# A change to a kernel

A Trainium2 kernel in Tile for eight cores. Each change is traced through the code before it is run; then its result is given, and at the end why.

## The inputs

From the reference program:

~~~python
kernel_name = 'mk_prb_d1_jaxref_r2_206248'
_drawn_inputs = setup_float32
def setup_float32(seed: int=0):
    np.random.seed(seed)
    _w = jnp.asarray
    def _L0_attn_setup():
        import jax, jax.numpy as jnp
        import numpy as np
        B, L, E, H = (4, 2048, 512, 16)
        D = E // H
        EPS = 0.0001
        key = jax.random.key(0)
        k1, k2, k3 = jax.random.split(key, 3)
        x = jax.random.normal(k1, (B, L, E), dtype=jnp.float32)
        W_qkv = jax.random.normal(k2, (E, 3 * E), dtype=jnp.float32) * (1.0 / np.sqrt(E))
        b_qkv = jnp.zeros((3 * E,), dtype=jnp.float32)
        W_out = jax.random.normal(k3, (E, E), dtype=jnp.float32) * (1.0 / np.sqrt(E))
        b_out = jnp.zeros((E,), dtype=jnp.float32)
        return {'x': x, 'W_qkv': W_qkv, 'b_qkv': b_qkv, 'W_out': W_out, 'b_out': b_out}
    _L0_attn_in = _L0_attn_setup()
    def _L0_ffn_setup():
        import jax, jax.numpy as jnp
        import numpy as np
        N_EXPERT_CAPACITY = 2
        key = jax.random.key(0)
        k1, k2, k3, k4 = jax.random.split(key, 4)
        B, S, D, E, F = (8, 512, 512, 8, 1024)
        x = jax.random.normal(k1, (B, S, D), dtype=jnp.float32)
        choice_w = jax.random.uniform(k2, (E, D), dtype=jnp.float32, minval=-1.0, maxval=1.0) * (1.0 / np.sqrt(D))
        w1 = jax.random.uniform(k3, (E, D, F), dtype=jnp.float32, minval=-1.0, maxval=1.0) * (1.0 / np.sqrt(D))
        w2 = jax.random.uniform(k4, (E, F, D), dtype=jnp.float32, minval=-1.0, maxval=1.0) * (1.0 / np.sqrt(F))
        return {'x': x, 'choice_w': choice_w, 'w1': w1, 'w2': w2}
    _L0_ffn_in = _L0_ffn_setup()
    _d = {'L0_attn_x': _L0_attn_in['x'], 'L0_attn_W_qkv': _L0_attn_in['W_qkv'], 'L0_attn_b_qkv': _L0_attn_in['b_qkv'], 'L0_attn_W_out': _L0_attn_in['W_out'], 'L0_attn_b_out': _L0_attn_in['b_out'], 'L0_ffn_choice_w': _L0_ffn_in['choice_w'], 'L0_ffn_w1': _L0_ffn_in['w1'], 'L0_ffn_w2': _L0_ffn_in['w2']}
    _x0 = _d['L0_attn_x']
    _d['L0_attn_x'] = jax.random.normal(jax.random.fold_in(jax.random.key(0), 1), (2, 4096, 512), dtype=_x0.dtype)
    del _x0
    return _d
def setup_float32(seed=0):
    import zlib
    import numpy as np
    out = dict(_drawn_inputs(seed))
    spreads = {'L0_attn_b_qkv': (0.0, 0.1), 'L0_attn_b_out': (0.0, 0.1)}
    factors = {}
    for name, (base, spread) in spreads.items():
        noise = np.random.default_rng([zlib.crc32(name.encode()), seed]).standard_normal(out[name].shape)
        drawn = base * np.exp(spread * noise) if base else spread * noise
        out[name] = jnp.asarray(drawn.astype(out[name].dtype))
    for name, factor in factors.items():
        out[name] = (out[name] * factor).astype(out[name].dtype)
    return out
def setup_inputs():
    return {k: jnp.asarray(v).astype(jnp.bfloat16) for k, v in setup_float32(0).items()}
~~~

## The kernel

This version passes the check below. Parts that the changes do not touch are left out, as marked.

~~~python
import numpy as np
from concourse import mybir, bass
from concourse.libnrt import (
    PhysicalAddress,
    get_dma_mask_from_physical,
    logical_to_physical_core_id,
)
BF = mybir.dt.bfloat16
F32 = mybir.dt.float32
I32 = mybir.dt.int32
ALU = mybir.AluOpType
ACTF = mybir.ActivationFunctionType
AX = mybir.AxisListType
SYNC_DEP = mybir.DependencyInfo(mybir.DependencyClass.Sync, mybir.DependencyReason.DATA)
ORDER_DEP = mybir.DependencyInfo(mybir.DependencyClass.NoSync, mybir.DependencyReason.DATA)
POOL = mybir.EngineType.Pool
SP = mybir.EngineType.SP
DVE = mybir.EngineType.DVE
ACT = mybir.EngineType.Activation
DRAM = bass.MemoryType.DRAM
PSUM = bass.MemoryType.PSUM
L = 4096
E = 512
F = 1024
KTOP = 1024
LN_EPS = 1e-5
ATT_EPS = 1e-4
NT = 8
STEPS = [(0, 2, 2), (2, 2, 6), (4, 2, 10), (6, 1, 13), (7, 1, 16)]
GROUP = [list(range(8))]
D_ROWS = L + 256
EDGES = (768, 1536)
LATE = {7: EDGES[0], 6: EDGES[1] + 128}
CUT = 2
def _row(t, q):
    row = (512 * t + 128 * q) ^ 3840
    return row + 128 * sum(row >= e for e in EDGES)
def _units(first, end):
    return [(h // 2, 2 * (h % 2) + i) for h in range(first, end) for i in range(2)]
def _shares(units, b):
    cores = [1, 2, 3] if b == 0 else [0, 1, 2, 3]
    pieces = [(t, q, 128 // CUT * i) for t, q in units for i in range(CUT)]
    room = {c: -(-len(pieces) // len(cores)) for c in cores}
    who = {}
    for own in (True, False):
        for pc in pieces:
            if pc in who:
                continue
            c = pc[1] if own else max(room, key=lambda k: room[k])
            if room.get(c, 0) > 0:
                who[pc] = c
                room[c] -= 1
    return [(*pc, who[pc]) for pc in pieces]
def input_shard_spec():
    return {
        "L0_attn_x": ("core_a", None, None),
        "L0_ffn_w1": (("core_b", "hbm"), None, None),
        "L0_ffn_w2": (("core_b", "hbm"), None, None),
    }
def _pa(logical, arm):
    ph = logical_to_physical_core_id(logical, arm.node_id_4, trn_type="TRN2")
    return PhysicalAddress.from_phys(ph, node_id=arm.node_id_4)
def _consts(nc):
# ... lines 64 to 75 left out
    jt = np.stack([np.tile(j * float(8 ** (6 - i)), 2) for i in range(7)])
    c["jtab"] = np.ascontiguousarray(np.broadcast_to(jt.reshape(1, 98), (128, 98))).astype(np.float32)
    pos = np.arange(L, dtype=np.float64)
    ang = np.pi / 2 * pos / L
    tok = (512 * np.arange(8)[None, :, None] + 128 * np.arange(4)[:, None, None] + p[None, None, :])
    tp = np.stack([np.cos(ang)[tok], np.sin(ang)[tok]], 1)
    c["tcol"] = np.ascontiguousarray(tp.transpose(0, 3, 1, 2).reshape(4 * 128, 16)).astype(np.float32)
    return c
def kernel(tc, ins, outs):
    nc = tc.nc
    x = ins["L0_attn_x"]
    wqkv = ins["L0_attn_W_qkv"]
    bqkv = ins["L0_attn_b_qkv"]
    wout = ins["L0_attn_W_out"]
    bout = ins["L0_attn_b_out"]
# ... lines 91 to 95 left out
    ct = {k: nc.inline_tensor(v, name="cst_" + k) for k, v in consts.items()}
# ... lines 97 to 100 left out
    with ExitStack() as es:
        cp = es.enter_context(tc.tile_pool(name="const", bufs=1))
        big = es.enter_context(tc.tile_pool(name="big", bufs=1))
        wk = es.enter_context(tc.tile_pool(name="work", bufs=2))
        sm = es.enter_context(tc.tile_pool(name="small", bufs=2))
        pm = es.enter_context(tc.tile_pool(name="pmm", bufs=3, space=PSUM))
        pt = es.enter_context(tc.tile_pool(name="ptr", bufs=2, space=PSUM))
        ps = es.enter_context(tc.tile_pool(name="psm", bufs=3, space=PSUM))
        dr = es.enter_context(tc.tile_pool(name="dram", bufs=1, space=DRAM))
        xt = big.tile([128, NT, E], BF, name="xt")
        xv = x.rearrange("b (t r) d -> (b r) t d", t=NT)
        cb = cp.tile([128, 704], BF, name="cb")
        cwr = cp.tile([8, E], BF, name="cwr")
        wqkv_s = big.tile([128, 4, 3 * E], BF, name="wqkv_s")
        jtab = cp.tile([128, 98], F32, name="jtab")
# ... lines 116 to 126 left out
        ones = cp.tile([128, 128], BF, name="ones")
        nc.gpsimd.memset(ones[:], 1.0)
        mhalf = cp.tile([128, 8], F32, name="mhalf")
        nc.gpsimd.memset(mhalf[:], -0.5)
        wq_r = wqkv.rearrange("(k p) f -> p k f", p=128)
        nc.sync.dma_start(out=wqkv_s[:, :, E : 3 * E], in_=wq_r[:, :, E : 3 * E])
        brow = cp.tile([1, E], BF, name="brow")
        nc.sync.dma_start(out=brow[:], in_=bqkv[E : 2 * E].rearrange("(o f) -> o f", o=1))
        tcol = cp.tile([128, 2, 8], F32, name="tcol")
        nc.sync.dma_start(
            out=tcol[:].rearrange("p a n -> p (a n)"), in_=ct["tcol"][bass.ds(q * 128, 128), :]
        )
        bq = cp.tile([128, 4], BF, name="bq")
        bqf = cp.tile([128, 4], F32, name="bqf")
        bv = cp.tile([128, 4, 32], BF, name="bv")
        bo = cp.tile([128, E], BF, name="bo")
        wout_s = big.tile([128, 4, E], BF, name="wout_s")
        w1s = big.tile([128, 2, 4, F], BF, name="w1s")
        w2s = big.tile([128, 2, 8, E], BF, name="w2s")
        D = dr.tile([D_ROWS, E], BF, name="D")
        stg = big.tile([128, 2, 8, E], BF, name="stg")
        zero = cp.tile([128, E], BF, name="zero")
        def held(gate, o, i):
            d = nc.sync.dma_start(out=o, in_=i)
            tc.add_manual_dep(d.ins, gate.ins.name, SYNC_DEP, reason="keep the queues free before")
            return d
# ... lines 153 to 155 left out
        with nc.allow_non_contiguous_dma(reason="512 bias elements"):
# ... lines 157 to 160 left out
        def loads_late(gate):
# ... lines 162 to 173 left out
            for e in range(2):
                for h in range(2):
                    if e == 1:
                        parts.append((w1s[:, 1, 2 * h : 2 * h + 2], w1r[1][:, 2 * h : 2 * h + 2]))
                for h in range(2):
                    parts.append((w2s[:, e, 4 * h : 4 * h + 4], w2r[e][:, 4 * h : 4 * h + 4]))
            for z in range(8):
                parts.append((Dz[z], zero[:].unsqueeze(1).to_broadcast([128, 4, E])))
            parts.append(
                (D[L:D_ROWS].rearrange("(p r) d -> p r d", p=128), zero[:].unsqueeze(1).to_broadcast([128, 2, E]))
            )
            chain = [gate, gate]
            for o, i in parts:
                chain.append(held(chain[-2], o, i))
        warm = pm.tile([128, E], F32, name="pmm")
        hot = wk.tile([128, E], BF, name="xg", bufs=8)
        nc.gpsimd.memset(hot[:], 0.0)
        for _ in range(20):
            nc.tensor.matmul(warm[:], lhsT=ones[:], rhs=hot[:], start=True, stop=True)
        cwt = cp.tile([128, 4, 8], BF, name="cwt")
        pcw = pt.tile([128, 4, 128], BF, name="ptr")
        for k in range(4):
            nc.tensor.transpose(pcw[:, k, 0:8], cwr[:, 128 * k : 128 * k + 128], ident[0:8, 0:8])
        xnT = big.tile([128, 4, NT, 128], BF, name="xnT")
        plog = ps.tile([128, NT, 8], F32, name="psm")
        MR = big.tile([128, 2, NT], F32, name="MR")
        mv = big.tile([128, NT, 2], F32, name="mv")
        nmr = big.tile([128, NT], F32, name="nmr")
        V2 = big.tile([128, 4, 2 * NT], F32, name="V2")
        V = big.tile([128, 4, NT * 2], F32, name="V")
        P2 = big.tile([128, 4, NT, 2], F32, name="P2")
# ... lines 205 to 208 left out
        ) as cc:
            def push(part_for, dst, sem):
                for arm in tc.SwitchCoreId([POOL], n=256):
                    r = arm.logical % 8
# ... lines 213 to 225 left out
            st6 = [sm.tile([128, 6], F32, name="st6", bufs=4) for _ in range(4)]
            def rstd(tp):
                t2 = slice(2 * tp, 2 * tp + 2)
                v = sm.tile([128, 2], F32, name="veps")
                nc.gpsimd.tensor_scalar(v[:], mv[:, t2, 1], LN_EPS, None, op0=ALU.add)
                nc.gpsimd.tensor_tensor(MR[:, 1, t2], v[:], mhalf[:, 0:2], op=ALU.pow)
                if tp < 2:
                    nc.gpsimd.tensor_tensor(nmr[:, t2], mv[:, t2, 0], MR[:, 1, t2], op=ALU.mult)
                    nc.gpsimd.tensor_scalar(nmr[:, t2], nmr[:, t2], -1.0, None, op0=ALU.mult)
# ... lines 235 to 244 left out
            def norm(t):
                xn[t] = wk.tile([128, E], BF, name="xn", bufs=3)
# ... lines 247 to 254 left out
                pp[t] = pt.tile([128, 4, 128], BF, name="ptr")
                for k in range(4):
                    nc.tensor.transpose(pp[t][:, k, :], xn[t][:, 128 * k : 128 * k + 128], ident[:])
            def evac(t):
                if t in (3, 5, 7):
                    nc.vector.tensor_copy(xnT[:, :, t, :], pp[t][:])
                else:
                    nc.scalar.copy(xnT[:, :, t, :], pp[t][:])
                for k in range(4):
                    nc.tensor.matmul(
                        plog[:, t, :], lhsT=xnT[:, k, t, :], rhs=cwt[:, k, :], start=k == 0, stop=k == 3
                    )
# ... lines 267 to 284 left out
            lmax = sm.tile([128, NT], F32, name="lmax")
            nc.vector.tensor_reduce(lmax[:], plog[:], axis=AX.X, op=ALU.max)
            lg = sm.tile([128, NT, 8], F32, name="lg")
# ... lines 288 to 290 left out
            ex = sm.tile([128, NT, 8], F32, name="ex")
            nc.scalar.activation(ex[:], lg[:], ACTF.Exp)
            den = sm.tile([128, NT], F32, name="den")
            nc.vector.tensor_reduce(den[:], ex[:], axis=AX.X, op=ALU.add)
            rden = sm.tile([128, NT], F32, name="rden")
# ... lines 296 to 303 left out
            thr = sm.tile([128, 2, 8], F32, name="thr")
# ... lines 305 to 307 left out
            iotaT = big.tile([128, 128, 32], BF, name="iotaT")
            cc.wait_inc(cc.sems[0], 16, acquire=[V2[:]])
            cc.wait_inc(cc.sems[1], 16, acquire=[V[:]])
        ki = big.tile([128, 4, NT * 2], I32, name="ki")
        gate0 = nc.vector.tensor_single_scalar(ki[:], V[:].bitcast(I32), 9, op=ALU.logical_shift_right)
        loads_late(gate0)
        nc.gpsimd.tensor_copy(bqf[:], bq[:])
        for z in range(4):
# ... lines 316 to 319 left out
            tc.add_manual_dep(g.ins, gate0.ins.name, SYNC_DEP, reason="not ahead of the exchange")
        key = big.tile([128, 2, 8, 4], F32, name="key")
# ... lines 322 to 325 left out
        for i in range(7):
            cmp = sm.tile([128, 2, 7, 32], BF, name="cmp")
# ... lines 328 to 333 left out
            cnt = sm.tile([128, 2, 7], BF, name="cnt")
            with nc.allow_low_precision(reason="counts up to 32 are exact in bf16"):
                nc.vector.tensor_reduce(cnt[:], cmp[:], axis=AX.X, op=ALU.add)
            pc = ps.tile([128, 2, 7], F32, name="psm")
# ... lines 338 to 344 left out
            g8 = sm.tile([128, 2, 8], F32, name="g8")
# ... lines 346 to 349 left out
            lo = sm.tile([128, 2], F32, name="lo")
            nc.vector.tensor_reduce(lo[:], g8[:], axis=AX.X, op=ALU.max)
            if i < 6:
                thr = sm.tile([128, 2, 8], F32, name="thr")
                nc.vector.tensor_tensor(
                    thr[:, :, 1:8],
                    jtab[:, 14 * i + 14 : 14 * i + 28].rearrange("p (e j) -> p e j", e=2),
                    lo[:].unsqueeze(2).to_broadcast([128, 2, 7]),
                    op=ALU.add,
                )
                nc.vector.tensor_copy(thr[:, :, 0:1], lo[:].unsqueeze(2))
        def pick(rows, other, dst, end, op):
            keep = sm.tile([128, 2, 1], F32, name="keep")
            nc.gpsimd.tensor_scalar(keep[:], rows, float(end), None, op0=op)
            dist = sm.tile([128, 2, 1], F32, name="dist")
            oth = other.unsqueeze(1).to_broadcast([128, 2, 1])
            nc.gpsimd.tensor_tensor(dist[:], rows, oth, op=ALU.subtract)
            nc.gpsimd.tensor_tensor(dist[:], dist[:], keep[:], op=ALU.mult)
            nc.gpsimd.tensor_tensor(dist[:], dist[:], oth, op=ALU.add)
            nc.gpsimd.tensor_copy(dst, dist[:])
        vals = big.tile([128, 2, 8, 32], BF, name="vals")
        gate = big.tile([128, 2, 8, 4], F32, name="gate")
# ... lines 372 to 379 left out
        for kind in range(2):
            vf = sm.tile([128, 32], F32, name="vf")
# ... lines 382 to 392 left out
        m4 = sm.tile([128, 2, 2, 32], BF, name="m4")
# ... lines 394 to 396 left out
        pw = ps.tile([128, 2, 128], F32, name="psm")
# ... lines 398 to 400 left out
        tot = sm.tile([128, 4, 33], F32, name="tot")
        nc.gpsimd.memset(tot[:, :, 0:1], 0.0)
        nc.vector.tensor_copy(tot[:, :, 1:33], pw[:, 1, :].rearrange("p (k c) -> p k c", k=4))
        off = sm.tile([128, 4, 33], F32, name="off")
# ... lines 405 to 408 left out
        need = sm.tile([128, 2], F32, name="need")
        nc.vector.tensor_scalar(need[:], off[:, 0:2, 32], -1.0, float(KTOP) - 63.5, op0=ALU.mult, op1=ALU.add)
        pos = sm.tile([128, 4, 32], F32, name="pos")
# ... lines 412 to 414 left out
        posm = sm.tile([128, 2, 32], F32, name="posm")
        sel = sm.tile([128, 2, 32], F32, name="sel")
# ... lines 417 to 425 left out
        bad = sm.tile([128, 2, len(early)], F32, name="bad")
# ... lines 427 to 433 left out
        flag = big.tile([128, 1], F32, name="flag")
        flags = big.tile([128, 8, 1], F32, name="flags")
        hi = sm.tile([128, 2, 32], F32, name="hi")
        nc.vector.tensor_scalar(hi[:], posm[:], 1.5 * 2.0**30, 1.5 * 2.0**30, op0=ALU.add, op1=ALU.subtract)
        nc.vector.tensor_tensor(sel[:], sel[:], m4[:, 0], op=ALU.add)
        slob = sm.tile([128, 2, 32], BF, name="slob")
        nc.vector.scalar_tensor_tensor(slob[:], posm[:], 63.5, hi[:], op0=ALU.add, op1=ALU.subtract)
        ns = sm.tile([128, 2, 32], F32, name="ns")
        nc.vector.tensor_scalar(ns[:], sel[:], -4096.0, 4096.0, op0=ALU.mult, op1=ALU.add)
        him = sm.tile([128, 2, 32], BF, name="him")
        nc.vector.tensor_tensor(him[:], hi[:], ns[:], op=ALU.add)
        idx = big.tile([128, 2, 8], I32, name="idx")
        gsel = big.tile([128, 2, 3, 8], F32, name="gsel")
        for e in range(2):
            qh = wk.tile([128, 8, 32], BF, name="qh")
# ... lines 449 to 451 left out
            rhs = wk.tile([128, 8, 8, 32], BF, name="rhs8")
            if e == 1:
                tc.add_manual_dep(first_.ins, oh_.ins.name, ORDER_DEP, reason="one list at a time")
# ... lines 455 to 460 left out
            pl = ps.tile([128, 8, 8], F32, name="psm")
            rhsf = rhs[:].rearrange("p v a c -> p (v a) c")
            for h in range(2):
                cs_ = slice(16 * h, 16 * h + 16)
                oh = wk.tile([128, 128, 16], BF, name="oh")
# ... lines 466 to 471 left out
                tc.add_manual_dep(oh_.ins, rhs_.ins.name, ORDER_DEP, reason="the values come first")
# ... lines 473 to 480 left out
            pls = sm.tile([128, 8, 8], F32, name="pls")
# ... lines 482 to 485 left out
            lists = nc.vector.tensor_tensor(
                gsel[:, e], pls[:, 2:8:2, :], pls[:, 3:8:2, :], op=ALU.add
            )
        rowi = big.tile([128, 2, 8], I32, name="rowi")
        rowf = big.tile([128, 2, 8], F32, name="rowf")
        idxD = big.tile([128, 2, 8], I32, name="idxD")
        late = big.tile([128, 2], F32, name="late")
        far = sm.tile([128, 2, 8], F32, name="far")
        bad1 = nc.vector.tensor_reduce(flag[:], bad[:].rearrange("p e i -> p (e i)"), axis=AX.X, op=ALU.max)
        tc.add_manual_dep(bad1.ins, lists.ins.name, ORDER_DEP, reason="the lists come first")
        nc.vector.tensor_single_scalar(rowi[:], idx[:], 3840, op=ALU.bitwise_xor)
        nc.gpsimd.tensor_copy(rowf[:], rowi[:])
        fars = []
        for edge in EDGES:
            far = sm.tile([128, 2, 8], F32, name="far")
            nc.gpsimd.tensor_scalar(far[:], rowf[:], float(edge), 128.0, op0=ALU.is_ge, op1=ALU.mult)
            fars.append(far)
        for far in fars:
            nc.gpsimd.tensor_tensor(rowf[:], rowf[:], far[:], op=ALU.add)
        nc.gpsimd.tensor_copy(idxD[:, :, 0:6], rowf[:, :, 0:6])
        for c, end in LATE.items():
            i = c - 6
            nc.gpsimd.tensor_scalar(late[:, i : i + 1], cb[:, 640:641], float(end), None, op0=ALU.add)
            pick(rowf[:, :, c : c + 1], late[:, i : i + 1], idxD[:, :, c : c + 1], end, ALU.is_lt)
        kc = big.tile([128, NT, 2, E], BF, name="kc")
        va = big.tile([128, NT, 4, 130], BF, name="va")
        nc.gpsimd.memset(va[:, :, :, 128:130], 1.0)
        for t in range(NT):
            pk = pm.tile([128, E], F32, name="pmm")
# ... lines 515 to 519 left out
            pv = pm.tile([128, E], F32, name="pmm")
# ... lines 521 to 525 left out
        sta = big.tile([128, 4, 2, 33], F32, name="sta")
        for g in range(4):
            pa_ = pm.tile([128, 2, 256], F32, name="pmm")
# ... lines 529 to 541 left out
        ssum = big.tile([128, 4, 2, 33], F32, name="ssum")
        with tc.collective(
            replica_groups=GROUP, alternate_barrier_sems=True, shared_outs=[ssum[:]], shared_ins=[sta[:]], sems=2
        ) as cc:
            s_got, s_rd = cc.sems
            flat = sta[:].rearrange("p g a e -> p (g a e)")
            for arm in tc.SwitchCoreId([POOL], n=256):
# ... lines 549 to 573 left out
                )
            cc.wait_inc(s_got, 16, acquire=[ssum[:]])
            cc.wait_inc(s_rd, 48, acquire_for_writing=[sta[:]])
        qT = big.tile([128, 4, 1024], BF, name="qT")
        for h in range(2):
            for g in range(4):
                pq = pm.tile([128, E], F32, name="pmm")
                for k in range(4):
# ... lines 582 to 587 left out
                    )
                nc.scalar.activation(qT[:, g, 512 * h : 512 * h + 512], pq[:], ACTF.Relu, bias=bqf[:, g : g + 1])
        kvb = big.tile([128, 4, 2, 132], BF, name="kvb")
        nc.gpsimd.memset(kvb[:], 0.0)
        tmpb = sm.tile([128, 4, 2, 32], F32, name="tmpb")
        nc.gpsimd.tensor_tensor(
            tmpb[:],
            ssum[:, :, :, 32:33].to_broadcast([128, 4, 2, 32]),
            bv[:].unsqueeze(2).to_broadcast([128, 4, 2, 32]),
            op=ALU.mult,
        )
        nc.gpsimd.tensor_tensor(ssum[:, :, :, 0:32], ssum[:, :, :, 0:32], tmpb[:], op=ALU.add)
        for h in range(4):
            s = slice(32 * h, 32 * h + 32)
            nc.scalar.copy(kvb[s, :, :, 33 * h : 33 * h + 33], ssum[s])
        xa = xt
        def context(t):
            cx = wk.tile([128, 16, 32], BF, name="cx")
            for gp in range(2):
                pab = []
                for a in range(2):
                    pcx = ps.tile([128, 2, 4, 33], F32, name="psm")
                    for gi in range(2):
                        g = 2 * gp + gi
                        nc.tensor.matmul(
                            pcx[:, gi].rearrange("p h e -> p (h e)"),
                            lhsT=qT[:, g, 128 * t : 128 * t + 128],
                            rhs=kvb[:, g, a, :],
                            start=True,
                            stop=True,
                        )
                    pab.append(pcx)
                cs = wk.tile([128, 8, 33], F32, name="cs")
                nc.scalar.activation(
                    cs[:], pab[1][:].rearrange("p g h e -> p (g h) e"), ACTF.Copy, scale=tcol[:, 1, t : t + 1]
                )
                cc_ = wk.tile([128, 8, 33], F32, name="cc_")
                nc.vector.scalar_tensor_tensor(
                    cc_[:], pab[0][:].rearrange("p g h e -> p (g h) e"), tcol[:, 0, t : t + 1], cs[:],
                    op0=ALU.mult, op1=ALU.add,
                )
                rd = sm.tile([128, 8], F32, name="rd")
                nc.vector.tensor_scalar(rd[:], cc_[:, :, 32], ATT_EPS, None, op0=ALU.add)
                nc.vector.reciprocal(rd[:], rd[:])
                nc.vector.tensor_tensor(
                    cx[:, 8 * gp : 8 * gp + 8, :],
                    cc_[:, :, 0:32],
                    rd[:].unsqueeze(2).to_broadcast([128, 8, 32]),
                    op=ALU.mult,
                )
            cxf = cx[:].rearrange("p h e -> p (h e)")
            pp = pt.tile([128, 4, 128], BF, name="ptr")
            for k in range(4):
                nc.tensor.transpose(pp[:, k, :], cxf[:, 128 * k : 128 * k + 128], ident[:])
            cxT = wk.tile([128, 4, 128], BF, name="cxT")
            nc.scalar.copy(cxT[:], pp[:])
            po = ps.tile([128, E], F32, name="psm")
            for k in range(4):
                nc.tensor.matmul(po[:], lhsT=cxT[:, k, :], rhs=wout_s[:, k, :], start=k == 0, stop=k == 3)
            nc.vector.tensor_tensor(xa[:, t, :], po[:], xt[:, t, :], op=ALU.add)
        def gather(e, c):
            xg = wk.tile([128, E], BF, name="xg", bufs=8)
            nc.gpsimd.indirect_dma_start(
                out=xg[:],
                out_offset=None,
                in_=xrows[:, :],
                in_offset=bass.IndirectOffsetOnAxis(ap=idx[:, e, c : c + 1], axis=0),
            )
            return xg
        def normalise(e, c0, xgs):
            n = len(xgs)
            xgT = wk.tile([128, 4, n, 128], BF, name="xgT%d" % n)
            for j, xg in enumerate(xgs):
                c = c0 + j
                xn = wk.tile([128, E], BF, name="xng")
                nc.vector.tensor_scalar(
                    xn[:], xg[:], gsel[:, e, 1, c : c + 1], gsel[:, e, 2, c : c + 1], op0=ALU.subtract, op1=ALU.mult
                )
                pp = pt.tile([128, 4, 128], BF, name="ptr")
                for k in range(4):
                    nc.tensor.transpose(pp[:, k, :], xn[:, 128 * k : 128 * k + 128], ident[:])
                nc.vector.tensor_copy(xgT[:, :, j, :], pp[:])
            return xgT
        scatters = [[], []]
        ys = {}
        def scatter(y, e, rows, end):
            sc = nc.gpsimd.indirect_dma_start(
                out=D[0:end, :],
                out_offset=bass.IndirectOffsetOnAxis(ap=rows, axis=0),
                in_=y[:],
                in_offset=None,
                compute_op=ALU.add,
            )
            for other in scatters[e]:
                tc.declare_no_dep(sc.ins, other.ins, reason="an expert's slots hold distinct tokens")
            scatters[e].append(sc)
        def scatter_chunk(e, c):
            scatter(ys[e, c], e, idxD[:, e, c : c + 1], LATE[c] + 128 if c in LATE else D_ROWS)
        def mlp(e, c0, n, xgT, store):
            hT = wk.tile([128, 8, n * 128], BF, name="hT%d" % n)
            fpb = 512 // (128 * n)
            for f0 in range(0, 8, fpb):
                ph = pm.tile([128, fpb, n * 128], F32, name="pmm")
                for fi in range(fpb):
                    for k in range(4):
                        nc.tensor.matmul(
                            ph[:, fi, :],
                            lhsT=w1s[:, e, k, 128 * (f0 + fi) : 128 * (f0 + fi) + 128],
                            rhs=xgT[:, k].rearrange("p j n -> p (j n)"),
                            start=k == 0,
                            stop=k == 3,
                        )
                nc.scalar.activation(hT[:, f0 : f0 + fpb, :], ph[:], ACTF.Silu)
            for j in range(n):
                c = c0 + j
                py = pm.tile([128, E], F32, name="pmm")
                for f in range(8):
                    nc.tensor.matmul(
                        py[:], lhsT=hT[:, f, 128 * j : 128 * j + 128], rhs=w2s[:, e, f, :], start=f == 0, stop=f == 7
                    )
                y = wk.tile([128, E], BF, name="y", bufs=4)
                nc.scalar.activation(y[:], py[:], ACTF.Copy, scale=gsel[:, e, 0, c : c + 1])
                ys[e, c] = y
                store(e, c)
        kcf = kc[:].rearrange("p t a f -> p (t a) f")
        slots = [kcf[:, 0:8, :], kcf[:, 8:16, :], stg[:, 0], stg[:, 1]]
        def finalize(units, with_flag=False, fine=False):
            groups = sorted({t for t, _ in units})
            stage = {g: slots[g % 4] for g in groups}
            halves = [(g, b, a) for g in groups for b in range(2) for a in (0, 2) if (g, a) in units]
            parts = {(g, b, a): stage[g][:, 4 * b + a : 4 * b + a + 2, :] for g, b, a in halves}
            nw = 2 * len(groups) if fine else 1
            lane = {(g, b): 2 * i + b if fine else 0 for i, g in enumerate(groups) for b in range(2)}
            with tc.collective(
                replica_groups=GROUP, alternate_barrier_sems=True,
                shared_outs=[*parts.values(), *([flags[:]] if with_flag else [])],
                shared_ins=[
                    *[D[_row(t, q) : _row(t, q) + 128] for t, q in units],
                    *[xa[:, t, :] for t in groups],
                    *([flag[:]] if with_flag else []),
                ],
                sems=8 + nw + with_flag,
            ) as cc:
                if with_flag:
                    cc.remote_dma_broadcast_einops(
                        flags[:], flag[:], remote_sem=cc.sems[nw + 8], repeat="R p f -> S p R f"
                    )
                for arm in tc.SwitchCoreId([POOL], n=256):
                    r = arm.logical % 8
                    base = arm.logical - r
                    b, qq = r // 4, r % 4
# ... lines 739 to 741 left out
                    if r == 0:
                        cc.wait_entry_barrier(synchronizes=list(parts.values()))
                    for t, q, p0, c in _shares(units, b):
                        pr = slice(p0, p0 + 128 // CUT)
                        wide = 16 if b == 0 else 8
                        n_rd += wide * ((c != qq) + (q == qq and c != q))
                        if c != qq:
                            continue
                        mask = get_dma_mask_from_physical(arm.pa.phys, root.phys)
                        row = _row(t, q) + p0
                        blk = D[row : row + 128 // CUT, :]
                        def src(ap, k):
                            if k == qq:
                                return bass.Src(ap)
                            return bass.Src(ap, pnc=_pa(base + 4 * b + k, arm).pnc, read_sem=s_rd[k].sem)
                        srcs = [src(blk, k) for k in range(4)]
                        srcs.append(src(xa[pr, t, :], q))
                        dst = bass.Dst(
                            stage[t][pr, 4 * b + q, :],
                            rid=root.rid,
                            pnc=root.pnc,
                            write_sem=cc.sems[lane[t, b]].sem,
                        )
                        cc.remote_dma_fused(
                            [bass.RemoteDMATransfer(dma_engine_mask=mask, pieces=[(srcs, [dst])], alu_op=bass.HOSTGEN_ALU_ADD)]
                        )
                    cc.wait_inc(s_rd[qq], n_rd, acquire_for_writing=[xa[:, t, :] for t in groups])
                    if r == 0:
                        n_of = {(g, k): sum(t == g for t, _ in units) * CUT * (8 if k else 16) for g in groups for k in range(2)}
                        if fine:
                            for i, k, g in sorted((i + 0.6 * k, k, g) for i, g in enumerate(groups) for k in range(2)):
                                cc.wait_inc(
                                    cc.sems[lane[g, k]], n_of[g, k],
                                    acquire=[ap for (g_, b_, _), ap in parts.items() if (g_, b_) == (g, k)],
                                )
                        else:
                            cc.wait_inc(cc.sems[0], sum(n_of.values()), acquire=list(parts.values()))
                if with_flag:
                    cc.wait_inc(cc.sems[nw + 8], 16, acquire=[flags[:]])
            for arm in tc.SwitchCoreId([SP], n=256):
                if arm.logical % 8 == 0:
                    for g, b, a in halves:
                        nc.sync.dma_start(
                            out=out[b, 512 * g + 128 * a : 512 * g + 128 * a + 256, :].rearrange("(r p) d -> p r d", r=2),
                            in_=parts[g, b, a],
                        )
        behind = {(0, 6): (8, 10), (0, 7): (10, 13)}
        def store(e, c):
            if (e, c) in behind:
                scatter_chunk(e, c)
                finalize(_units(*behind[e, c]))
            else:
                scatter_chunk(e, c)
        xgs = [[gather(e, c) for c in range(STEPS[0][0], STEPS[0][0] + STEPS[0][1])] for e in range(2)]
        xgT = [normalise(e, STEPS[0][0], xgs[e]) for e in range(2)]
        at_end = {0: (0, 2), 1: (2, 6), 2: (6, 8), 4: (13, 16)}
        for i, (c0, n, _) in enumerate(STEPS):
            with ExitStack() as order:
                if n == 1:
                    order.enter_context(tc.manual_schedule(engines={POOL}))
                for t in range(4 * i, min(4 * i + 4, NT)):
                    context(t)
                if i + 1 < len(STEPS):
                    d0, m, _ = STEPS[i + 1]
                    xgs = [[gather(e, c) for c in range(d0, d0 + m)] for e in range(2)]
                for e in range(2):
                    mlp(e, c0, n, xgT[e], store)
                    if i + 1 < len(STEPS):
                        xgT[e] = normalise(e, d0, xgs[e])
                if i in at_end:
                    finalize(_units(*at_end[i]), with_flag=i == 0, fine=i + 1 == len(STEPS))
        again = big.tile([128, 1], F32, name="again")
        nc.vector.tensor_reduce(again[:], flags[:].rearrange("p r f -> p (r f)"), axis=AX.X, op=ALU.max)
        againi = big.tile([128, 1], I32, name="againi")
        nc.vector.tensor_copy(againi[:], again[:])
        redo = nc.values_load(againi[0:1, 0:1], engines=[POOL, SP], min_val=0, max_val=1)
        with tc.If(redo > 0):
            for c, end in LATE.items():
                rows = sm.tile([128, 2, 1], I32, name="rows")
                pick(rowf[:, :, c : c + 1], late[:, c - 6 : c - 5], rows[:], end, ALU.is_ge)
                for e in range(2):
                    scatter(ys[e, c], e, rows[:, e], D_ROWS)
            for h in range(0, 13, 4):
                finalize(_units(h, min(h + 4, 13)))
~~~

## The check

Each version is built for the chip and then run in the instruction-level simulator with its race detector on. The run must end, and the outputs must be finite and agree with the reference within bounds. A version can fail by a data race, a semaphore race, a deadlock, NaN or inf, wrong values, a read of memory that it has not written, or a refusal by the build. The simulator fills memory that was never written with NaN and refuses most reads of bytes that still belong to an earlier tile. Tile gives a tile its slot at its first write; tiles of one tag take their slots in the order in which the code first writes them, while other ready work may be reordered; a deadlock over slots is found when the kernel is built.

## Change 1, to the kernel above

~~~diff
--- before.py
+++ after.py
@@ -26,15 +26,17 @@
 LN_EPS = 1e-5
 ATT_EPS = 1e-4
 NT = 8
-STEPS = [(0, 2, 2), (2, 2, 6), (4, 2, 10), (6, 1, 13), (7, 1, 16)]
+STEPS = [(0, 2, 3), (2, 2, 7), (4, 2, 11), (6, 1, 13), (7, 1, 16)]
 GROUP = [list(range(8))]
-D_ROWS = L + 256
-EDGES = (768, 1536)
-LATE = {7: EDGES[0], 6: EDGES[1] + 128}
+EDGES = [(768, (7,)), (1280, (6,)), (2304, (4, 5)), (3328, (2, 3))]
+D_ROWS = L + 128 * sum(len(cs) for _, cs in EDGES)
+LATE = [(cs, e + 128 * sum(len(c) for _, c in EDGES[:i])) for i, (e, cs) in enumerate(EDGES)]
 CUT = 2
 def _row(t, q):
     row = (512 * t + 128 * q) ^ 3840
-    return row + 128 * sum(row >= e for e in EDGES)
+    return row + 128 * sum(len(cs) for e, cs in EDGES if row >= e)
+def _span(t):
+    return max(_row(t, q) for q in range(4)) + 128
 def _units(first, end):
     return [(h // 2, 2 * (h % 2) + i) for h in range(first, end) for i in range(2)]
 def _shares(units, b):
@@ -79,7 +81,9 @@
     ang = np.pi / 2 * pos / L
     tok = (512 * np.arange(8)[None, :, None] + 128 * np.arange(4)[:, None, None] + p[None, None, :])
     tp = np.stack([np.cos(ang)[tok], np.sin(ang)[tok]], 1)
-    c["tcol"] = np.ascontiguousarray(tp.transpose(0, 3, 1, 2).reshape(4 * 128, 16)).astype(np.float32)
+    rows = np.array([[_row(t, q) for t in range(8)] for q in range(4)])[:, None, :] + p[None, :, None]
+    tq = np.concatenate([tp.transpose(0, 3, 1, 2).reshape(4, 128, 16), rows], 2)
+    c["tcol"] = np.ascontiguousarray(tq.reshape(4 * 128, 24)).astype(np.float32)
     return c
 def kernel(tc, ins, outs):
     nc = tc.nc
@@ -132,10 +136,9 @@
         nc.sync.dma_start(out=wqkv_s[:, :, E : 3 * E], in_=wq_r[:, :, E : 3 * E])
         brow = cp.tile([1, E], BF, name="brow")
         nc.sync.dma_start(out=brow[:], in_=bqkv[E : 2 * E].rearrange("(o f) -> o f", o=1))
-        tcol = cp.tile([128, 2, 8], F32, name="tcol")
-        nc.sync.dma_start(
-            out=tcol[:].rearrange("p a n -> p (a n)"), in_=ct["tcol"][bass.ds(q * 128, 128), :]
-        )
+        tcolr = cp.tile([128, 24], F32, name="tcolr")
+        nc.sync.dma_start(out=tcolr[:], in_=ct["tcol"][bass.ds(q * 128, 128), :])
+        tcol = tcolr[:, 0:16].rearrange("p (a n) -> p a n", a=2)
         bq = cp.tile([128, 4], BF, name="bq")
         bqf = cp.tile([128, 4], F32, name="bqf")
         bv = cp.tile([128, 4, 32], BF, name="bv")
@@ -180,7 +183,7 @@
             for z in range(8):
                 parts.append((Dz[z], zero[:].unsqueeze(1).to_broadcast([128, 4, E])))
             parts.append(
-                (D[L:D_ROWS].rearrange("(p r) d -> p r d", p=128), zero[:].unsqueeze(1).to_broadcast([128, 2, E]))
+                (D[L:D_ROWS].rearrange("(p r) d -> p r d", p=128), zero[:].unsqueeze(1).to_broadcast([128, 6, E]))
             )
             chain = [gate, gate]
             for o, i in parts:
@@ -359,10 +362,11 @@
                 )
                 nc.vector.tensor_copy(thr[:, :, 0:1], lo[:].unsqueeze(2))
         def pick(rows, other, dst, end, op):
-            keep = sm.tile([128, 2, 1], F32, name="keep")
+            n = rows.shape[2]
+            keep = sm.tile([128, 2, n], F32, name="keep%d" % n)
             nc.gpsimd.tensor_scalar(keep[:], rows, float(end), None, op0=op)
-            dist = sm.tile([128, 2, 1], F32, name="dist")
-            oth = other.unsqueeze(1).to_broadcast([128, 2, 1])
+            dist = sm.tile([128, 2, n], F32, name="dist%d" % n)
+            oth = other.unsqueeze(1).to_broadcast([128, 2, n])
             nc.gpsimd.tensor_tensor(dist[:], rows, oth, op=ALU.subtract)
             nc.gpsimd.tensor_tensor(dist[:], dist[:], keep[:], op=ALU.mult)
             nc.gpsimd.tensor_tensor(dist[:], dist[:], oth, op=ALU.add)
@@ -489,24 +493,28 @@
         rowi = big.tile([128, 2, 8], I32, name="rowi")
         rowf = big.tile([128, 2, 8], F32, name="rowf")
         idxD = big.tile([128, 2, 8], I32, name="idxD")
-        late = big.tile([128, 2], F32, name="late")
-        far = sm.tile([128, 2, 8], F32, name="far")
+        late = big.tile([128, len(LATE), 2], F32, name="late")
         bad1 = nc.vector.tensor_reduce(flag[:], bad[:].rearrange("p e i -> p (e i)"), axis=AX.X, op=ALU.max)
         tc.add_manual_dep(bad1.ins, lists.ins.name, ORDER_DEP, reason="the lists come first")
         nc.vector.tensor_single_scalar(rowi[:], idx[:], 3840, op=ALU.bitwise_xor)
         nc.gpsimd.tensor_copy(rowf[:], rowi[:])
         fars = []
-        for edge in EDGES:
-            far = sm.tile([128, 2, 8], F32, name="far")
-            nc.gpsimd.tensor_scalar(far[:], rowf[:], float(edge), 128.0, op0=ALU.is_ge, op1=ALU.mult)
+        for edge, cs in EDGES:
+            far = sm.tile([128, 2, 8], F32, name="far", bufs=4)
+            nc.gpsimd.tensor_scalar(far[:], rowf[:], float(edge), 128.0 * len(cs), op0=ALU.is_ge, op1=ALU.mult)
             fars.append(far)
         for far in fars:
             nc.gpsimd.tensor_tensor(rowf[:], rowf[:], far[:], op=ALU.add)
-        nc.gpsimd.tensor_copy(idxD[:, :, 0:6], rowf[:, :, 0:6])
-        for c, end in LATE.items():
-            i = c - 6
-            nc.gpsimd.tensor_scalar(late[:, i : i + 1], cb[:, 640:641], float(end), None, op0=ALU.add)
-            pick(rowf[:, :, c : c + 1], late[:, i : i + 1], idxD[:, :, c : c + 1], end, ALU.is_lt)
+        nc.gpsimd.tensor_copy(idxD[:, :, 0:2], rowf[:, :, 0:2])
+        for i, (cs, end) in enumerate(LATE):
+            n, c = len(cs), slice(cs[0], cs[-1] + 1)
+            for j in range(n):
+                nc.gpsimd.tensor_scalar(
+                    late[:, i, j : j + 1], cb[:, 640:641], float(end + 128 * j), None, op0=ALU.add
+                )
+            pick(rowf[:, :, c], late[:, i, 0:n], idxD[:, :, c], end, ALU.is_lt)
+        own = big.tile([128, 8], I32, name="own")
+        nc.gpsimd.tensor_copy(own[:], tcolr[:, 16:24])
         kc = big.tile([128, NT, 2, E], BF, name="kc")
         va = big.tile([128, NT, 4, 130], BF, name="va")
         nc.gpsimd.memset(va[:, :, :, 128:130], 1.0)
@@ -601,6 +609,15 @@
             s = slice(32 * h, 32 * h + 32)
             nc.scalar.copy(kvb[s, :, :, 33 * h : 33 * h + 33], ssum[s])
         xa = xt
+        scatters = [[], [], []]
+        last = []
+        def behind_others(sc, kind):
+            for other in scatters[kind]:
+                tc.declare_no_dep(sc.ins, other.ins, reason="distinct tokens")
+            for other in [other for k, other in last if k != kind][-8:]:
+                tc.add_manual_dep(sc.ins, other.ins.name, SYNC_DEP, reason="sums into the same rows")
+            scatters[kind].append(sc)
+            last.append((kind, sc))
         def context(t):
             cx = wk.tile([128, 16, 32], BF, name="cx")
             for gp in range(2):
@@ -645,6 +662,15 @@
             for k in range(4):
                 nc.tensor.matmul(po[:], lhsT=cxT[:, k, :], rhs=wout_s[:, k, :], start=k == 0, stop=k == 3)
             nc.vector.tensor_tensor(xa[:, t, :], po[:], xt[:, t, :], op=ALU.add)
+        def residual(t):
+            sc = nc.gpsimd.indirect_dma_start(
+                out=D[0 : _span(t), :],
+                out_offset=bass.IndirectOffsetOnAxis(ap=own[:, t : t + 1], axis=0),
+                in_=xa[:, t, :],
+                in_offset=None,
+                compute_op=ALU.add,
+            )
+            behind_others(sc, 2)
         def gather(e, c):
             xg = wk.tile([128, E], BF, name="xg", bufs=8)
             nc.gpsimd.indirect_dma_start(
@@ -668,21 +694,20 @@
                     nc.tensor.transpose(pp[:, k, :], xn[:, 128 * k : 128 * k + 128], ident[:])
                 nc.vector.tensor_copy(xgT[:, :, j, :], pp[:])
             return xgT
-        scatters = [[], []]
         ys = {}
-        def scatter(y, e, rows, end):
+        def scatter(y, e, rows, end, alone=False):
             sc = nc.gpsimd.indirect_dma_start(
                 out=D[0:end, :],
                 out_offset=bass.IndirectOffsetOnAxis(ap=rows, axis=0),
-                in_=y[:],
+                in_=y,
                 in_offset=None,
                 compute_op=ALU.add,
             )
-            for other in scatters[e]:
-                tc.declare_no_dep(sc.ins, other.ins, reason="an expert's slots hold distinct tokens")
-            scatters[e].append(sc)
+            if not alone:
+                behind_others(sc, e)
+        ends = {c: end + 128 * len(cs) for cs, end in LATE for c in cs}
         def scatter_chunk(e, c):
-            scatter(ys[e, c], e, idxD[:, e, c : c + 1], LATE[c] + 128 if c in LATE else D_ROWS)
+            scatter(ys[e, c], e, idxD[:, e, c : c + 1], ends.get(c, D_ROWS))
         def mlp(e, c0, n, xgT, store):
             hT = wk.tile([128, 8, n * 128], BF, name="hT%d" % n)
             fpb = 512 // (128 * n)
@@ -705,13 +730,17 @@
                     nc.tensor.matmul(
                         py[:], lhsT=hT[:, f, 128 * j : 128 * j + 128], rhs=w2s[:, e, f, :], start=f == 0, stop=f == 7
                     )
-                y = wk.tile([128, E], BF, name="y", bufs=4)
-                nc.scalar.activation(y[:], py[:], ACTF.Copy, scale=gsel[:, e, 0, c : c + 1])
+                if 2 <= c < 6:
+                    i = 16 * (4 * e + c - 2)
+                    y = iotaT[:, i : i + 16, :].rearrange("p a b -> p (a b)")
+                else:
+                    y = wk.tile([128, E], BF, name="y", bufs=4)[:]
+                nc.scalar.activation(y, py[:], ACTF.Copy, scale=gsel[:, e, 0, c : c + 1])
                 ys[e, c] = y
                 store(e, c)
         kcf = kc[:].rearrange("p t a f -> p (t a) f")
         slots = [kcf[:, 0:8, :], kcf[:, 8:16, :], stg[:, 0], stg[:, 1]]
-        def finalize(units, with_flag=False, fine=False):
+        def finalize(units, with_flag=False, fine=False, inside=None):
             groups = sorted({t for t, _ in units})
             stage = {g: slots[g % 4] for g in groups}
             halves = [(g, b, a) for g in groups for b in range(2) for a in (0, 2) if (g, a) in units]
@@ -723,11 +752,12 @@
                 shared_outs=[*parts.values(), *([flags[:]] if with_flag else [])],
                 shared_ins=[
                     *[D[_row(t, q) : _row(t, q) + 128] for t, q in units],
-                    *[xa[:, t, :] for t in groups],
                     *([flag[:]] if with_flag else []),
                 ],
                 sems=8 + nw + with_flag,
             ) as cc:
+                if inside is not None:
+                    inside()
                 if with_flag:
                     cc.remote_dma_broadcast_einops(
                         flags[:], flag[:], remote_sem=cc.sems[nw + 8], repeat="R p f -> S p R f"
@@ -744,7 +774,7 @@
                     for t, q, p0, c in _shares(units, b):
                         pr = slice(p0, p0 + 128 // CUT)
                         wide = 16 if b == 0 else 8
-                        n_rd += wide * ((c != qq) + (q == qq and c != q))
+                        n_rd += wide * (c != qq)
                         if c != qq:
                             continue
                         mask = get_dma_mask_from_physical(arm.pa.phys, root.phys)
@@ -755,7 +785,6 @@
                                 return bass.Src(ap)
                             return bass.Src(ap, pnc=_pa(base + 4 * b + k, arm).pnc, read_sem=s_rd[k].sem)
                         srcs = [src(blk, k) for k in range(4)]
-                        srcs.append(src(xa[pr, t, :], q))
                         dst = bass.Dst(
                             stage[t][pr, 4 * b + q, :],
                             rid=root.rid,
@@ -765,7 +794,7 @@
                         cc.remote_dma_fused(
                             [bass.RemoteDMATransfer(dma_engine_mask=mask, pieces=[(srcs, [dst])], alu_op=bass.HOSTGEN_ALU_ADD)]
                         )
-                    cc.wait_inc(s_rd[qq], n_rd, acquire_for_writing=[xa[:, t, :] for t in groups])
+                    cc.wait_inc(s_rd[qq], n_rd, acquire_for_writing=[D[_row(t, q) : _row(t, q) + 128] for t, q in units])
                     if r == 0:
                         n_of = {(g, k): sum(t == g for t, _ in units) * CUT * (8 if k else 16) for g in groups for k in range(2)}
                         if fine:
@@ -785,16 +814,16 @@
                             out=out[b, 512 * g + 128 * a : 512 * g + 128 * a + 256, :].rearrange("(r p) d -> p r d", r=2),
                             in_=parts[g, b, a],
                         )
-        behind = {(0, 6): (8, 10), (0, 7): (10, 13)}
+        behind = {(0, 6): (9, 11), (0, 7): (11, 13)}
         def store(e, c):
             if (e, c) in behind:
                 scatter_chunk(e, c)
-                finalize(_units(*behind[e, c]))
+                finalize(_units(*behind[e, c]), fine=True)
             else:
                 scatter_chunk(e, c)
         xgs = [[gather(e, c) for c in range(STEPS[0][0], STEPS[0][0] + STEPS[0][1])] for e in range(2)]
         xgT = [normalise(e, STEPS[0][0], xgs[e]) for e in range(2)]
-        at_end = {0: (0, 2), 1: (2, 6), 2: (6, 8), 4: (13, 16)}
+        at_end = {0: (0, 3), 1: (3, 7), 2: (7, 9), 4: (13, 16)}
         for i, (c0, n, _) in enumerate(STEPS):
             with ExitStack() as order:
                 if n == 1:
@@ -804,22 +833,31 @@
                 if i + 1 < len(STEPS):
                     d0, m, _ = STEPS[i + 1]
                     xgs = [[gather(e, c) for c in range(d0, d0 + m)] for e in range(2)]
+                for t in range(3) if i == 0 else ():
+                    residual(t)
                 for e in range(2):
                     mlp(e, c0, n, xgT[e], store)
                     if i + 1 < len(STEPS):
                         xgT[e] = normalise(e, d0, xgs[e])
                 if i in at_end:
-                    finalize(_units(*at_end[i]), with_flag=i == 0, fine=i + 1 == len(STEPS))
+                    finalize(
+                        _units(*at_end[i]),
+                        with_flag=i == 0,
+                        fine=i + 1 == len(STEPS),
+                        inside=(lambda: [residual(t) for t in range(3, NT)]) if i == 1 else None,
+                    )
         again = big.tile([128, 1], F32, name="again")
         nc.vector.tensor_reduce(again[:], flags[:].rearrange("p r f -> p (r f)"), axis=AX.X, op=ALU.max)
         againi = big.tile([128, 1], I32, name="againi")
         nc.vector.tensor_copy(againi[:], again[:])
         redo = nc.values_load(againi[0:1, 0:1], engines=[POOL, SP], min_val=0, max_val=1)
         with tc.If(redo > 0):
-            for c, end in LATE.items():
-                rows = sm.tile([128, 2, 1], I32, name="rows")
-                pick(rowf[:, :, c : c + 1], late[:, c - 6 : c - 5], rows[:], end, ALU.is_ge)
+            for i, (cs, end) in enumerate(LATE):
+                n = len(cs)
+                rows = sm.tile([128, 2, n], I32, name="rows%d" % n)
+                pick(rowf[:, :, cs[0] : cs[0] + n], late[:, i, 0:n], rows[:], end, ALU.is_ge)
                 for e in range(2):
-                    scatter(ys[e, c], e, rows[:, e], D_ROWS)
+                    for j, c in enumerate(cs):
+                        scatter(ys[e, c], e, rows[:, e, j : j + 1], D_ROWS, alone=True)
             for h in range(0, 13, 4):
                 finalize(_units(h, min(h + 4, 13)))
~~~

### Trace

1. The hunks in order.
- Constants: `STEPS` ends become 3, 7, 11, 13, 16. `EDGES` becomes four (edge, chunks) pairs, `LATE` becomes a list, and `_span` is new.
- `_consts`: `tcol` grows to 24 columns with `_row` values. `tcolr` replaces tile `tcol`, which is now a view.
- `loads_late`: the zero tail of D uses broadcast 6.
- `pick`: width n, with tags `keep%d` and `dist%d`.
- Index block: four `far` buffers, `late` as [128,4,2], new tile `own`.
- `behind_others` and `residual` are new; `scatter` gains `alone`.
- `mlp`: y for chunks 2 to 5 lives in `iotaT`.
- `finalize`: xa is dropped from `shared_ins` and from the sources, the `n_rd` term changes, `inside` is new, and the acquire is now on D.
- `behind`, `at_end` and the main loop move by one half; residuals 0 to 2 are issued at i = 0, and 3 to 7 inside the collective at i = 1. The redo loops over lists.

2. D's size. The chunk counts are 1+1+2+2 = 6, so `D_ROWS` = 4096+768 = 4864. The tail D[4096:4864] is 768 = 128·6 rows, which matches broadcast 6. `LATE` starts are 768, 1280+128 = 1408, 2304+256 = 2560 and 3328+512 = 3840. The shift jumps there by 128, 128, 256 and 256, so the spare rows 768-895, 1408-1535, 2560-2815 and 3840-4095 hold no token. This agrees.

3. Do late chunks miss rows already sent? Half h has unshifted rows from 3840-256h.
- `(0,3)` sends rows from 3328; chunks 2, 3 keep only D rows below 3840, which are unshifted rows below 3328.
- `(3,7)` sends from 2304; chunks 4, 5 keep below 2560.
- `(9,11)` reaches 1280; chunk 6 keeps below 1408.
- `(11,13)` reaches 768, the edge of chunk 7.
The `ends` values 4096, 2816, 1536 and 896 bound those writes. The split is consistent. How `bad` uses the `STEPS` ends is left out.

4. `far`: all four are computed from unmodified `rowf` before the additions, and `bufs=4` keeps all four alive. `pick` with n = 2: `late[:, i, 0:n]` is [128,2], unsqueezed to [128,1,2] and broadcast to [128,2,2]. The late columns are written for j below n just before use. GPSIMD touches only SBUF here. This closes.

5. `own`: the rows array is [4,1,8]+[1,128,1] = [4,128,8], concatenated with 16 columns to 24. Values up to 4863 are exact in F32, and the copy converts to I32. Each core loads its own q. `tcol` is columns 0:16 viewed as (2,8), the old layout.

6. y in `iotaT`: i = 16·(4e+c-2) runs 0, 16, ... to 112 for e=1, c=5, so i+16 = 128 is the last bound, and 16·32 = 512 = E. The eight slices are disjoint, so the redo can still read them. Tag `y` is left with chunks 0, 1, 6 and 7 of two experts, eight writes over four slots; the last four are chunks 6 and 7, which the redo needs. The tile dependencies order these against the one-hot reads of `iotaT`.

7. Accumulating scatters. The Trainium skill's DMA page warns that an accumulate loses writes that land in between on the same bytes, so cross-kind order must be by completion. Sequence: R0 R1 R2, (0,0) (0,1) (1,0) (1,1), R3..R7, (0,2)... For (0,2) the last eight others are R2, (1,0), (1,1) and R3..R7; R0 and R1 fall out, but (1,0) already waited for them. For (1,2): (0,1), R3..R7, (0,2), (0,3); (0,0) falls out, yet R3 waited for it. Same-kind scatters name distinct rows. The spare rows shared by both experts are ordered by the cross-kind edges. This closes.

8. Semaphore counts. A piece handled by core c makes each other core k serve one read, so `n_rd += wide * (c != qq)` matches four D sources without xa. The destination still gets one transfer per piece, so `n_of` stands. With `fine=True`, `(9,11)` has t = 4, 5, so nw = 4 and lanes 0 to 3 are each waited once. The `with_flag` index nw+8 is unchanged.

9. Are all residuals in D before each send? `(0,3)` sends t=0 and t=1 q0,1; R0 to R2 are issued first. For i = 1, `_units(3, 7)` gives h = 3, 4, 5, 6, that is (1,2),(1,3),(2,0..3),(3,0),(3,1). So t = 3 is sent, and its residual is `residual(3)`, issued by `inside()` after the `with tc.collective(...)` has been entered. R4 to R7 belong to h from 8 up and touch D below 2304, outside these units.

10. Does R3 overlap the shared input? `_row(3,0)`: 1536^3840 = 2304, plus 512 = 2816; `_row(3,1)` = 2944. So the sent blocks are D[2816:3072]. `_span(3)` = 2944+128 = 3072, and `own[:, 3]` on core qq = 0 names 2816-2943 exactly. R3 writes rows listed in `shared_ins`.

11. Who reads them? For b = 0, `_shares` uses cores [1,2,3]: 16 pieces, room 6 each. The own pass gives q=1, 2, 3 their four pieces each; the q=0 pieces of (2,0),(3,0) go to other cores. So a core among 1 to 3 reads rows 2816-2943 of core 0's D through `bass.Src(ap, pnc=..., read_sem=...)`. The reader's own Pool order says nothing about core 0's scatter. The only cross-core order before the read is the collective's entry, whose `shared_ins` state what is ready; core 0's R3 is traced after that entry.

12. Does anything printed after `inside()` order it? `cc.wait_entry_barrier` is called only for r == 0 and synchronizes `parts`, the outputs. `s_rd` counts reads done, not data ready. `behind_others` orders R3 only against scatters of its own core. No increment follows R3 that a reader waits for. Lines 739 to 741 are left out and could hold more, but no printed wait joins R3's completion to the remote read. The other blocks, such as (3,0) for b = 1, are handled by their own core, where the DMA page still asks for the completion semaphore before a dependent DMA.

13. The removed form had xa itself in `shared_ins`, written by `context` before the collective was entered, so it had no such gap. Residuals 0 to 2 would have covered the old bound h < 6; the bound is now 7.

14. Weighing. Layout, indices, counts and scatter chains close. The remaining fault is R3 accumulating into D[2816:3072] after the collective's entry while a peer reads core 0's rows for h = 6, with nothing printed ordering the two. The detector would meet this before any comparison of values, where a missing residual would show. The one doubt is whether the collective signals its inputs ready only after writes made inside it. The forecast is a data race.

Verdict before the run: it fails with a data race (chance of passing: 30 in 100).

### Result

The version failed with a data race.

~~~text
concourse.bass_interp.WorkerRaceCondition: Worker process crashed during simulation: 1 (exit code 1)
Worker 1 raised bass_rust.RaceCondition: Multi-core race on D_146: prior op issued by core 0, current op issued by core 3 (detected on core 0)
READ(D_146) without proper synchronization with prior op WRITE(D_146) that updates DMASW7_88 to 64, but this READ only waited on DMASW7_88 >= 48. The prior op is SDMA packet #31 on SWDGE queue 0 (qPoolDynamic) engine 0.
Prior Instruction I-3787 :  PL DMACopy wait:S[DMAHOSTGEN3_88]>=48 out=[dt.bfloat16@D_146_set:[[512, 3072], [1, 512]]] in=[dt.bfloat16@xt_119_set+1536:[[4096, 128], [1, 512]], dt.int32@own_1204_set+3:[[8, 128], [1, 1]], R[Pool_last_index_3785]] queue=qPoolDynamic mode=Copy oob_is_err=True cce_op=AluOpType.add single_packet=False ant_dge_precooked=False  update:S[DMASW7_88]+=16 layer=timed_kernel
Current Instruction I-3841 :  PL RemoteDMAHostgenTriggerAnt wait:S[DMASW7_88]>=64 out=[dt.bfloat16@stg_147_set+4096:[[8192, 64], [1, 512]]] in=[dt.bfloat16@D_146_set+1441792:[[1, 1], [1, 32768]], dt.bfloat16@D_146_set+1441792:[[1, 1], [1, 32768]], dt.bfloat16@D_146_set+1441792:[[1, 1], [1, 32768]], dt.bfloat16@D_146_set+1441792:[[1, 1], [1, 32768]]] local_sem_update=SyncUpdate(sync_type='semaphore', id=113, ant_name='DMAHOSTGEN0_88', update_mode='sem-add-imm', update_value=16, update_reg=None) dma_engine_masks=[65535] alu_ops=[1] n_srcs=[4] n_dsts=[1] dst_core_ids=[4] dst_routing_ids=[0] dst_w [cut]
Prior Instruction Traceback:
File "kernel.py", line 843, in kernel
finalize(
File "kernel.py", line 760, in finalize
inside()
~~~

## Trying a fix

Steps 10 to 12 found this fault: 1441792 / 512 is row 2816 of `D_146`; core 3's I-3841 reads core 0's rows while `residual(3)`, I-3787, traced from `inside()`, is unordered. R3 must precede the collective's entry; `context(3)` already allows that at i = 0.

~~~diff
--- before.py
+++ after.py
@@ -834,5 +834,5 @@
                     d0, m, _ = STEPS[i + 1]
                     xgs = [[gather(e, c) for c in range(d0, d0 + m)] for e in range(2)]
-                for t in range(3) if i == 0 else ():
+                for t in range(4) if i == 0 else ():
                     residual(t)
                 for e in range(2):
@@ -845,5 +845,5 @@
                         with_flag=i == 0,
                         fine=i + 1 == len(STEPS),
-                        inside=(lambda: [residual(t) for t in range(3, NT)]) if i == 1 else None,
+                        inside=(lambda: [residual(t) for t in range(4, NT)]) if i == 1 else None,
                     )
         again = big.tile([128, 1], F32, name="again")
~~~

R3 now precedes the entry of `finalize` for `(3, 7)`, whose `shared_ins` include its rows. R4 to R7 write at most `D[0:2304]`, below the rows from 2816 that this collective sends. In `behind_others`, scatter (1,2) sees exactly eight others, R0 to R3 and four of expert 0, so no order is lost. The risk left is a second race or a wrong value behind the first, in the moved halves or the slots in `iotaT`. Chance of passing: 80 in 100.

The patched version passed the check.

The run confirms that `residual(3)` before the entry of the (3, 7) collective removes the reported race; the moved halves and the `iotaT` slots passed with it, but the patched version was not run on a chip. It is a cure. R3 now precedes all eight expert scatters of step indexes 0 and 1, where it followed them before; the cross-kind edges ordered it against them in both versions, so only the direction of that order changes. A call at step index 1 before `finalize` would also order it.

## Why change 1 failed

The deciding rule is that the entry handshake of a collective covers only writes to the shared inputs that are traced before it; the message and the passing run bear this out. No printed signal that a reader waits for is sent after the residuals either, so `residual(t)` inside is sound here only for rows that no other core reads in this collective.

Before the change no add of a residual into D existed: xa was itself a source, written by `context` ahead of the entry.

A chip may be harmed too (not run). A partial sum read early could miss the residual; the Trainium skill's DMA page asks for the first DMA's completion semaphore before a dependent read.

The trace in hindsight. The forecast was right. Steps 9 to 12 decided it; step 11's share-out, rerun, gives piece (3,0,0) to core 3, exactly as reported. Step 7 has a false order: "(1,0) (1,1), R3..R7, (0,2)". The `mlp` calls of step index 1 come before its `finalize`, so in the failing version (0,2), (0,3), (1,2), (1,3) precede R3. The others of (0,2) are then five: R0, R1, R2, (1,0), (1,1). Those of (1,2) are seven, R0, R1, R2 and (0,0) to (0,3), so step 7 is also wrong that "(0,0) falls out" and that R3 stands between them. R3 waits for all eight earlier expert scatters, so the chain still closes. In the patched version R3 comes before the expert scatters, and R4 to R7 each wait for all eight. Step 12 noted that lines were left out and rested on the printed waits. The result settles step 14's doubt: the entry signal does not cover writes made inside the collective.

To carry over. When a write to a shared input is moved inside a collective, list the rows that this very collective sends and check that the write touches none of them, or that each remote reader waits for a signal sent after the write has completed; the entry orders a remote read only behind what was traced before it.
